# A change to a kernel

A Trainium2 kernel in raw Bass for eight cores. Each change is traced through the code before it is run; then its result is given, and at the end why.

## The inputs

From the reference program:

~~~python
kernel_name = 'mk_seq_postln_d1_jaxref_1024_2b0b7f'
~~~

The reference program's inputs, by name, type and shape, before any split over the cores:

~~~text
L0_attn_x: float32 [4, 4096, 1024]
L0_attn_W_in: float32 [1024, 3072]
L0_attn_b_in: float32 [3072]
L0_attn_k0: float32 [1, 1024, 128]
L0_attn_k1: float32 [1, 1024, 128]
L0_attn_gamma: float32 [1024]
L0_attn_beta: float32 [1024]
L0_attn_W_out: float32 [1024, 1024]
L0_attn_b_out: float32 [1024]
L0_ffn_norm1_w: float32 [1024]
L0_ffn_w1: float32 [4096, 1024]
L0_ffn_act_scale: float32 [1]
L0_ffn_act_bias: float32 [1]
L0_ffn_norm2_w: float32 [4096]
L0_ffn_w2: float32 [1024, 4096]
~~~

## The kernel

This version passes the check below. Parts that the changes do not touch are left out, as marked.

~~~python
import numpy as np
import ml_dtypes
import concourse.bass as bass
import concourse.mybir as mybir
from concourse.bass_utils import run_bass_kernel_spmd
F32 = mybir.dt.float32
BF16 = mybir.dt.bfloat16
F16 = mybir.dt.float16
F8 = mybir.dt.float8e4
OP = mybir.AluOpType
ACT = mybir.ActivationFunctionType
AX = mybir.AxisListType.X
BFnp = ml_dtypes.bfloat16
D = 1024
OPROJ = 3072
HID = 4096
KS = 128
TILE = 128
NHALO = 2
NT = 16
NALL = NHALO + NT
NWELEM = float(HID * D)
_TRIG_NAMES = ("wf1a", "wf1b", "wf2a", "wf2b", "winv1", "nwinv1", "winv2",
               "mc", "mi", "mb")
def _phase_pair(phase_int, sgn):
    P = np.mod(phase_int, 256).astype(np.int64)
    S = np.asarray(sgn, np.float64).copy()
    quarter = (P % 64 == 0)
    v0 = np.select([P == 0, P == 64, P == 128, P == 192], [0.0, 1.0, 0.0, -1.0])
    S = np.where(quarter, S * v0, S)
    P = np.where(quarter, 64, P)
    return P.astype(np.float32), S.astype(np.float32)
def _host_consts():
    N = 256
# ... lines 35 to 37 left out
    def put(name, phase, sgn):
        P, S = _phase_pair(phase, np.broadcast_to(np.asarray(sgn, np.float64),
                                                  P0.shape))
        c["P_" + name] = P
        c["SGN_" + name] = S
# ... lines 43 to 75 left out
_CONST_SPECS = (("trig_p", [128, 1280], BF16), ("trig_s", [128, 1280], BF16),
                ("ones_sq", [128, 128], F32))
_ENGS = ("tensor", "vector", "scalar", "gpsimd", "sync")
_DMA_LANES = {"DS": 12, "DQ": 12}
_SEMS = (("T", "V", "S", "Q")
         + tuple(f"DS{i}" for i in range(_DMA_LANES["DS"]))
         + tuple(f"DQ{i}" for i in range(_DMA_LANES["DQ"])))
_INC = {"tensor": "T", "vector": "V", "scalar": "S", "gpsimd": "Q"}
class Sch:
    def __init__(self):
        self.ops = {e: [] for e in _ENGS}
        self.cnt = {s: 0 for s in _SEMS}
        self.lane = {"DS": 0, "DQ": 0}
    @staticmethod
    def _flat(toks):
        out = []
        def rec(d):
            if not d:
                return
            if isinstance(d, tuple) and len(d) == 2 and isinstance(d[0], str):
                out.append(d)
                return
            for x in d:
                rec(x)
        rec(tuple(toks))
        return tuple(out)
    def op(self, eng, fn, after=(), inc=True):
        sem = _INC[eng] if inc else None
        if sem:
            self.cnt[sem] += 1
        self.ops[eng].append((fn, self._flat(after), sem, 1))
        return (sem, self.cnt[sem]) if sem else None
    def dma(self, eng, out, in_, after=(), **kw):
        q = "DQ" if eng == "gpsimd" else "DS"
        sem = f"{q}{self.lane[q]}"
        self.lane[q] = (self.lane[q] + 1) % _DMA_LANES[q]
        after = self._flat(after)
        if self.cnt[sem] > 0:
            after = after + ((sem, self.cnt[sem]),)
        self.cnt[sem] += 16
        self.ops[eng].append((lambda e: e.dma_start(out=out, in_=in_, **kw), after, sem, 16))
        return (sem, self.cnt[sem])
    def everything(self):
        return tuple((s, v) for s, v in self.cnt.items() if v > 0)
    def replay(self, eng_name, e, sems):
        waited = {}
        for fn, after, sem, by in self.ops[eng_name]:
# ... lines 123 to 136 left out
    def __init__(self, nc):
        self.nc = nc
        self.base = (nc.sbuf_base + 31) // 32 * 32
        self.total = nc.sbuf_top - self.base
        self.cur = 0
    def alloc(self, name, shape, dtype):
        per_part = int(np.prod(shape[1:])) * mybir.dt.size(dtype)
        off = (self.cur + 31) // 32 * 32
        self.cur = off + per_part
        assert self.cur <= self.total, \
            f"SBUF arena overflow at {name}: {self.cur} > {self.total}"
        return self.nc.alloc_sbuf_tensor_at(name, shape, dtype,
                                            offset=self.base + off)
def build_nc():
    nc = bass.Bass("TRN2", target_bir_lowering=False)
    dram = {}
    def din(name, shape, dtype=F32):
        dram[name] = nc.dram_tensor(name, shape, dtype, kind="ExternalInput").ap()
        return dram[name]
# ... lines 156 to 159 left out
    b_in = din("b_in", [1, OPROJ])
# ... lines 161 to 173 left out
    out_d = nc.dram_tensor("out", [NT * TILE, D], F32, kind="ExternalOutput").ap()
    sc_xp = nc.dram_tensor("sc_xp", [NT * TILE, D], BF16, kind="Internal").ap()
    ar = Arena(nc)
    A = ar.alloc
    ones_sq = A("ones_sq", [128, 128], F32)
    trig = A("trig", [128, 7 * 128], BF16)
    hm_s = A("hm_s", [128, NHALO], F32)
    cc = A("cc", [128, 4], F32)
    asab = A("asab", [128, 2], F32)
    wsum = [A(f"wsum{i}", [128, 32], F32) for i in range(2)]
    wq = [A(f"wq{i}", [128, 4], F32) for i in range(2)]
    ln = {p: A("ln" + p, [128, 5 * NALL], F32) for p in "12"}
    xp_t = [A("xp0", [128, D], BF16)]
    stat = A("stat", [128, 8 * NT], F32)
    ch = A("ch", [128, 8 * 2 * NT], F32)
    mv3 = A("mv3", [128, 5 * NT], F32)
    bnst = A("bnst", [128, 24], F32)
    ss2 = A("ss2", [128, 4 * NT], F32)
    am2 = A("am2", [128, 4 * NT], F32)
    stg = [A(f"stg{i}", [128, 1024], F32) for i in range(3)]
    stg7 = A("stg7", [128, 1024], F32)
    o_wq1 = ar.cur
    wq1 = A("wq1", [128, 8 * HID], F8)
    o_wq2 = ar.cur
    wq2a = A("wq2a", [128, 16 * D], F8)
    o_free = ar.cur
    Wg = [A(f"Wg{g}", [128, 8 * D], BF16) for g in range(3)]
    Wo = A("Wo", [128, 8 * D], BF16)
    o_K = ar.cur
    Ktab = [[A(f"K{k}{n}", [128, D], BF16) for n in "CIB"] for k in range(2)]
    o_beff = ar.cur
    beff = [A(f"beff{g}", [128, D], BF16) for g in range(3)]
    bo = A("bo", [128, D], BF16)
    o_xr = ar.cur
    xr = [A(f"xr{i}", [128, D], F32) for i in range(4)]
    o_xn = ar.cur
    xn = [A(f"xn{i}", [128, D], BF16) for i in range(2)]
    xnT = [A(f"xnT{i}", [128, D], BF16) for i in range(3)]
    o_v = ar.cur
    v_b = [A(f"v{i}", [128, D], BF16) for i in range(2)]
    x1_b = A("x1b", [128, D], BF16)
    o_x2 = ar.cur
    x2_b = A("x2b", [128, D], BF16)
    o_y1 = ar.cur
    y1 = [A(f"y1_{i}", [128, D], BF16) for i in range(2)]
    y2 = A("y2", [128, D], BF16)
    y2T = A("y2T", [128, D], BF16)
    Pb = [A(f"Pb{i}", [128, D], BF16) for i in range(4)]
    xpo = A("xpo", [128, D], BF16)
    ar.cur = o_wq1
    wst = [A(f"wst{i}", [128, D], F32) for i in range(8)]
    ar.cur = o_wq2
    stg += [A(f"stg{i}", [128, 1024], F32) for i in range(3, 7)] + [stg7]
    ar.cur = o_free + 8 * D * 2
    tg = [A(f"tg{i}", [128, 1280], BF16) for i in range(2)]
    tg += [A(f"tg{i}", [128, 1280], F32) for i in range(2, 5)]
    ar.cur = o_x2
    trigk = A("trigk", [128, 3 * 128], F32)
    gamma_s = A("gamma_s", [128, 8], F32)
    beta_s = A("beta_s", [128, 8], F32)
    assert ar.cur <= o_x2 + D * 2
    ar.cur = o_free
    wq2b = A("wq2b", [128, 16 * D], F8)
    ar.cur = o_free + 8 * D
    t1 = [A("t1_0", [128, D], F32)]
    sqj = [A("sqj0", [128, D], BF16)]
    q16 = [A("q16_0", [128, D], F16)]
    assert ar.cur == o_free + 8 * D * 2
    t1.append(A("t1_1", [128, D], F32))
    sqj.append(A("sqj1", [128, D], BF16))
    q16 += [A(f"q16_{i}", [128, D], F16) for i in (1, 2)]
    xp_t += [A(f"xp{i}", [128, D], BF16) for i in (1, 2)]
    xq2o = [A("xq2o0", [128, D], BF16)]
    assert ar.cur == o_free + 16 * D * 2
    nw2r = A("nw2r", [128, HID], BF16)
    xq2o.append(A("xq2o1", [128, D], BF16))
    xq1T1 = A("xq1T1", [128, D], BF16)
    assert ar.cur <= o_free + 24 * D * 2
    ar.cur = o_K
    t2f = {2: A("t2f2", [128, D], F32)}
    ar.cur = o_K + 3 * D * 2
    t2f[3] = A("t2f3", [128, D], F32)
    ar.cur = o_beff
    t2f[0], t2f[1] = (A(f"t2f{i}", [128, D], F32) for i in range(2))
    ar.cur = o_xr + 2 * D * 4
    r1s = [A(f"r1s{i}", [128, D], F32) for i in range(2)]
    ar.cur = o_xn
    xq1 = A("xq1", [128, D], BF16)
    xq1T = [A("xq1T0", [128, D], BF16), xq1T1]
    nw1r = A("nw1r", [128, D], BF16)
    ar.cur = o_v
    xq2T = [A(f"xq2T{i}", [128, D], BF16) for i in range(4)]
    assert ar.cur == o_y1
    out_t = A("outb", [128, D], F32)
    sch = Sch()
    op, dma = sch.op, sch.dma
    from contextlib import ExitStack
    ctx = ExitStack()
    ps = [ctx.enter_context(nc.psum_tensor(f"ps{i}", [128, 1024], F32)) for i in range(4)]
    sems = {s: ctx.enter_context(nc.semaphore("sem_" + s)) for s in _SEMS}
    free = {}
    F = free.get
    turn = [0, 1, 2, 3]
    def rot():
        i = turn.pop(0)
        turn.append(i)
        return i, F(f"ps{i}")
    def half(i, h):
        return ps[i][:, h * 512:(h + 1) * 512]
    def act(out, in_, func, after=(), **kw):
        return op("scalar", lambda e: e.activation(out, in_, func, **kw), after)
    def tt(out, a, b, o, after=()):
        return op("vector", lambda e: e.tensor_tensor(out, a, b, o), after)
    def ts(out, a, s1, s2, o0, o1=None, after=()):
        if o1 is None:
            return op("vector", lambda e: e.tensor_scalar(out, a, s1, None, o0), after)
        return op("vector", lambda e: e.tensor_scalar(out, a, s1, s2, o0, o1), after)
    def stt(out, a, s, b, o0, o1, after=()):
        return op("vector", lambda e: e.scalar_tensor_tensor(out, a, s, b, o0, o1), after)
    def table(sid, after=()):
        op("scalar", lambda e: e.add_instruction(mybir.InstLoadActFuncSet(
            name=nc.get_next_instruction_name(), act_func_set_id=sid, ins=[], outs=[])),
           after, inc=False)
    from concourse.hw_specs import get_activation_tables
    sin_set = log_set = None
    for _i, _funcs in enumerate(get_activation_tables(nc.m.arch).values()):
        fs = set(_funcs)
        if sin_set is None and ACT.Sin in fs:
            sin_set = _i
        if log_set is None and {ACT.Identity, ACT.Square, ACT.Relu, ACT.Abs, ACT.Sign,
                                ACT.Ln, ACT.Exp}.issubset(fs):
            log_set = _i
    MAGIC = 12582912.0
    tok_c = None
    for i, val in enumerate((1e-5, 1e-8, -MAGIC)):
        tok_c = op("vector", (lambda i, val: lambda e: e.memset(cc[:, i:i + 1], val))(i, val))
    eps5, eps8, nmagic = (cc[:, i:i + 1] for i in range(3))
    def xsrc(j):
        return x_halo[j * TILE:(j + 1) * TILE, :] if j < NHALO else \
            x_own[(j - NHALO) * TILE:(j - NHALO + 1) * TILE, :]
    tok_x, tok_ln1, tok_xn, tok_xnT, tok_xadd = {}, {}, {}, {}, {}
    tok_v, tok_x1, tok_x2, tok_y1, tok_y2, tok_y2T = {}, {}, {}, {}, {}, {}
    tok_r, tok_ln2, tok_st, out_ps = {}, {}, {}, {}
    def xload(j):
        tok_x[j] = dma("sync", xr[j % 4][:], xsrc(j), (F(f"xr{j % 4}"),))
    tok_tp = dma("sync", tg[0][:], dram["c_trig_p"])
    tok_ts = dma("sync", tg[1][:], dram["c_trig_s"])
    tok_bt = dma("sync", beta_s[:], beta_t)
    tok_gm = dma("sync", gamma_s[:], gamma_t)
    tok_kT = [dma("sync", stg[3 + k_][:], kT_d[k_]) for k_ in range(2)]
    xload(0)
    xload(1)
    tok_ones = dma("sync", ones_sq[:], dram["c_ones_sq"])
    acc = stg[5:8]
    tok_bin = []
    for g in range(3):
        z = op("vector", (lambda g: lambda e: e.memset(acc[g][:], 0.0))(g))
        tok_bin.append(dma("sync", acc[g][0:1, :], b_in[:, g * D:(g + 1) * D], (z,)))
    tok_hm = dma("sync", hm_s[:], hm)
    tok_wst = [None] * 24
    def wst_load(p, after=()):
        g, c = divmod(p, 8)
        tok_wst[p] = dma("gpsimd", wst[p % 8][:],
                         W_in[c * 128:(c + 1) * 128, g * D:(g + 1) * D], after)
    for p in range(8):
# ... lines 339 to 345 left out
    def trig_sin():
        tP, tA, tB, tC = (tg[i][:] for i in (0, 2, 3, 4))
        k = ts(tA, tP, _chi, None, OP.mult, after=(tok_tp,))
        k = stt(tB, tP, _clo, tA, OP.mult, OP.add, (k,))
        k = ts(tA, tP, 128.5, None, OP.is_gt, after=(k,))
        k = stt(tC, tA, -_thi, tB, OP.mult, OP.add, (k,))
        k = stt(tB, tA, -_tlo, tC, OP.mult, OP.add, (k,))
        tok_trig["s"] = act(tC, tB, ACT.Sin, (k,))
        table(log_set)
    def trig_signs():
        k = tok_trig["s"]
        tok_trig["k"] = tt(trigk[:], tg[4][:, 896:1280], tg[1][:, 896:1280], OP.mult, (k, tok_ts))
        tok_trig["f"] = tt(trig[:], tg[4][:, 0:896], tg[1][:, 0:896], OP.mult)
        free["tg"] = tok_trig["f"]
    wf = {n: trig[:, i * 128:(i + 1) * 128] for i, n in enumerate(_TRIG_NAMES[:7])}
    km = [trigk[:, i * 128:(i + 1) * 128] for i in range(3)]
    def rsqrt(tmp, dst, src, n, eps, after):
        a = act(tmp, src, ACT.Ln, (after, tok_c), scale=1.0 / n, bias=eps)
        return act(dst, tmp, ACT.Exp, (a,), scale=-0.5)
    def ln_stats(pre, j, buf, sink, after):
        nmu, sq, lv, rs, nmr = (ln[pre][:, 5 * j + i:5 * j + i + 1] for i in range(5))
        a = act(sink[:], buf[:], ACT.Identity, after, scale=-1.0 / D, accum_out=nmu)
        b = act(sink[:], buf[:], ACT.Square, (a,), bias=nmu, accum_out=sq)
        b = rsqrt(lv, rs, sq, D, eps5, b)
        return act(nmr, nmu, ACT.Identity, (b,), scale=rs)
    def ln_norm(pre, j, buf, dst, tok):
        rs, nmr = ln[pre][:, 5 * j + 3:5 * j + 4], ln[pre][:, 5 * j + 4:5 * j + 5]
        return act(dst[:], buf[:], ACT.Identity, (tok,), scale=rs, bias=nmr)
    def ln1(j):
        t = ln_stats("1", j, xr[j % 4], xn[j % 2], (tok_x[j], F(f"xn{j % 2}")))
        tok_xn[j] = ln_norm("1", j, xr[j % 4], xn[j % 2], t)
        if j < NHALO:
            free[f"xr{j % 4}"] = tok_xn[j]
        tok_xnT[j] = dma("sync", xnT[j % 3][:].rearrange("p (j r) -> p j r", j=8), xn[j % 2][:],
                         (tok_xn[j], F(f"xnT{j % 3}")), transpose=True)
        free[f"xn{j % 2}"] = tok_xnT[j]
    tok_wg = [None] * 3
    tok_beff = [None] * 3
    tok_cast, tok_acc = [None] * 24, [None] * 24
    def refill(p):
        if p + 8 < 24 and tok_cast[p] and tok_acc[p]:
            wst_load(p + 8, (tok_cast[p], tok_acc[p]))
    def cast(p):
        g, c = divmod(p, 8)
        tok_cast[p] = tok_wg[g] = act(
            Wg[g][:, c * D:(c + 1) * D], wst[p % 8][:], ACT.Identity,
            (tok_wst[p], tok_gm, F("tg") if g else None), scale=gamma_s[:, c:c + 1])
        refill(p)
    def beta_sum(p):
        g, c = divmod(p, 8)
        w = wst[p % 8]
        tok_acc[p] = stt(acc[g][:], w[:], beta_s[:, c:c + 1], acc[g][:], OP.mult, OP.add,
                         (tok_wst[p], tok_acc[p - 1] if c else (tok_bt, tok_bin[g])))
        refill(p)
    def bias(g):
        i, fr = rot()
        mm = None
        for h in range(2):
            mm = op("tensor", (lambda h: lambda e: e.matmul(
                half(i, h), ones_sq[:], acc[g][:, h * 512:(h + 1) * 512], start=True,
                stop=True))(h), (fr, tok_acc[8 * g + 7], tok_ones), inc=(h == 1))
        tok_beff[g] = act(beff[g][:], ps[i][:], ACT.Identity, (mm,))
        free[f"ps{i}"] = tok_beff[g]
        free[f"stg{5 + g}"] = mm
        if g == 2:
            free["wst"] = (tok_cast[23], tok_acc[23])
            free["x2"] = (tok_K[0], tok_K[1], tok_cast[23], tok_acc[23])
    tok_K = [None, None]
    def filter_part(k_, n):
        i, fr = rot()
        mm = None
        for h in range(2):
            mm = op("tensor", (lambda h: lambda e: e.matmul(
                half(i, h), km[n], stg[3 + k_][:, h * 512:(h + 1) * 512],
                start=True, stop=True))(h), (fr, tok_trig["k"], tok_kT[k_]), inc=(h == 1))
        tok_K[k_] = op("vector", lambda e: e.tensor_copy(Ktab[k_][n][:], ps[i][:]), (mm,))
        free[f"ps{i}"] = tok_K[k_]
        free[f"stg{3 + k_}"] = mm
    def project(j, g):
        i, fr = rot()
        mm = None
        for h in range(2):
            for c in range(8):
                mm = op("tensor", (lambda h, c: lambda e: e.matmul(
                    half(i, h), xnT[j % 3][:, c * 128:(c + 1) * 128],
                    Wg[g][:, c * D + h * 512:c * D + (h + 1) * 512],
                    start=(c == 0), stop=(c == 7)))(h, c),
                    (tok_xnT[j], tok_wg[g], fr) if h == 0 and c == 0 else (),
                    inc=(h == 1 and c == 7))
        if g == (2 if j >= 2 else j):
            free[f"xnT{j % 3}"] = mm
        return i, mm
    v_ps = {}
    def proj_v(j, out=True):
        v_ps[j] = project(j, 0)
        if j == NALL - 1:
            free["Wg0"] = free["sqj0"] = free["t1_0"] = free["q16_0"] = v_ps[j][1]
        if out:
            proj_v_out(j)
    def proj_v_out(j):
        i, mm = v_ps[j]
        dst = v_b[j % 2]
        t = tt(dst[:], ps[i][:], beff[0][:], OP.add, (mm, tok_beff[0], F(f"v{j % 2}")))
        free[f"ps{i}"] = t
        if j < NHALO:
            t = ts(dst[:], dst[:], hm_s[:, j:j + 1], None, OP.mult, after=(t, tok_hm))
        tok_v[j] = t
    def proj_gate(j, g):
        i, mm = project(j, g)
        dst = (x1_b, x2_b)[g - 1]
        t = tt(dst[:], ps[i][:], beff[g][:], OP.add, (mm, tok_beff[g], F(f"x{g}")))
        free[f"ps{i}"] = t
        (tok_x1, tok_x2)[g - 1][j] = t
        if j == NALL - 1:
            seam(g, mm, t)
    def conv_fwd(k_, prev, cur, tp, tc):
        banks = []
        for a, b in (("wf1a", "wf1b"), ("wf2a", "wf2b")):
            i, fr = rot()
            mm = None
            for h in range(2):
                s = slice(h * 512, (h + 1) * 512)
                op("tensor", (lambda a, i, h, s: lambda e: e.matmul(
                    half(i, h), wf[a], prev[:, s], start=True, stop=False))(a, i, h, s),
                    (fr, tp, tok_trig["f"]), inc=False)
                mm = op("tensor", (lambda b, i, h, s: lambda e: e.matmul(
                    half(i, h), wf[b], cur[:, s], start=False, stop=True))(b, i, h, s),
                    (tc,), inc=(h == 1))
            banks.append((i, mm))
        return banks
    def conv_prod(k_, banks):
        toks = []
        for n, (re, tab) in enumerate(((0, 0), (0, 1), (1, 1), (1, 2))):
            i, mm = banks[re]
            toks.append(tt(Pb[n][:], ps[i][:], Ktab[k_][tab][:], OP.mult,
                           (mm, tok_K[k_], F(f"Pb{n}"))))
            free[f"ps{i}"] = toks[-1]
        free[f"K{k_}"] = toks[-1]
        return toks
    def conv_inv(toks):
        i, fr = rot()
        mm = None
        for n, w in enumerate(("winv1", "winv2", "nwinv1", "winv2")):
            for h in range(2):
                s = slice(h * 512, (h + 1) * 512)
                mm = op("tensor", (lambda n, w, h, s: lambda e: e.matmul(
                    half(i, h), wf[w], Pb[n][:, s], start=(n == 0), stop=(n == 3),
                    skip_group_check=True))(n, w, h, s),
                    (fr, toks[n]), inc=(n == 3 and h == 1))
        for n in range(4):
            free[f"Pb{n}"] = mm
        return i, mm
    def gate1(j, i, mm):
        tok_y1[j] = tt(y1[j % 2][:], ps[i][:], x1_b[:], OP.mult,
                       (mm, tok_x1[j], F(f"y1_{j % 2}")))
        free[f"ps{i}"] = tok_y1[j]
        free["x1"] = tok_y1[j]
    def gate2(j, i, mm):
        tok_y2[j] = tt(y2[:], ps[i][:], x2_b[:], OP.mult, (mm, tok_x2[j], F("y2")))
        free[f"ps{i}"] = tok_y2[j]
        free["x2"] = tok_y2[j]
        tok_y2T[j] = dma("sync", y2T[:].rearrange("p (j r) -> p j r", j=8), y2[:],
                         (tok_y2[j], F("y2T")), transpose=True)
        free["y2"] = tok_y2T[j]
    def project_out(j):
        i, fr = rot()
        mm = None
        for h in range(2):
            for c in range(8):
                mm = op("tensor", (lambda h, c: lambda e: e.matmul(
                    half(i, h), y2T[:, c * 128:(c + 1) * 128],
                    Wo[:, c * D + h * 512:c * D + (h + 1) * 512],
                    start=(c == 0), stop=(c == 7)))(h, c),
                    (tok_y2T[j], tok_wo, fr) if h == 0 and c == 0 else (),
                    inc=(h == 1 and c == 7))
        free["y2T"] = mm
        out_ps[j] = (i, mm)
    def residual(j):
        i, mm = out_ps[j]
        b = xr[j % 4]
        tok_r[j] = stt(b[:], b[:], 2.0, ps[i][:], OP.mult, OP.add, (mm, tok_xadd[j]))
        free[f"ps{i}"] = tok_r[j]
    def w_piece(w, n):
        if w == 0:
            c, dc = divmod(n, 8)
            return (w1_t[dc * 128:(dc + 1) * 128, c * 1024:(c + 1) * 1024],
                    wq1[:, dc * HID + c * 1024:dc * HID + (c + 1) * 1024])
        return (w2_t[n * 128:(n + 1) * 128, :],
                (wq2a, wq2b)[n // 16][:, (n % 16) * D:(n % 16 + 1) * D])
    jobs = [("sum", 0, n) for n in range(32)] + [("sum", 1, n) for n in range(8)]
    for n in range(24):
        jobs += [("round", 0, n), ("sum", 1, 8 + n)]
    jobs += [("round", 0, n) for n in range(24, 32)]
    jobs += [("round", 1, n) for n in range(32)]
    jbuf = [k % 8 for k in range(96)]
    for n in range(32):
        may = [0, 1, 2, 7] + [b for b in (4, 5, 6) if n < 4 * (b - 3)]
        jbuf.append(min(may, key=lambda b: max([-1] + [k for k, x in enumerate(jbuf) if x == b])))
    jnext = [None] * 128
    first = []
    seen = {}
    for k_, b_ in enumerate(jbuf):
        if b_ in seen:
            jnext[seen[b_]] = k_
        else:
            first.append(k_)
        seen[b_] = k_
    jload = [None] * 128
    tok_wsum = [[None] * 32, [None] * 32]
    tok_wqd = {}
    tok_scale = [None, None]
    njob = [0]
    def job_load(k_):
        kind, w, n = jobs[k_]
        b = jbuf[k_]
        jload[k_] = dma("gpsimd", stg[b][:], w_piece(w, n)[0], (F(f"stg{b}"),))
    tok_u = {}
    def whole(k_):
        kind, w, n = jobs[k_]
        if kind == "round" and k_ not in tok_u:
            assert tok_scale[w]
            b = stg[jbuf[k_]]
            tok_u[k_] = op("gpsimd", lambda e: e.tensor_scalar(
                b[:], b[:], wq[w][:, 1:2], MAGIC, OP.mult, OP.add), (jload[k_], tok_scale[w]))
    def work(count):
        for k_ in range(njob[0], min(128, njob[0] + count)):
            kind, w, n = jobs[k_]
            b = stg[jbuf[k_]]
            whole(k_)
            if k_ + 1 < 128:
                whole(k_ + 1)
            if kind == "sum":
                t = act(b[:], b[:], ACT.Abs, (jload[k_],), accum_out=wsum[w][:, n:n + 1])
                tok_wsum[w][n] = t
            else:
                dst = w_piece(w, n)[1]
                over = free["wst"] if w == 0 else F(f"stg{3 + n // 4}") if n < 16 else \
                    free["Wg0"] if n < 24 else free["q1_0"]
                t = act(dst, b[:], ACT.Sign, (tok_u[k_], tok_c, over), bias=nmagic,
                        saturate=False)
                tok_wqd[w, n] = t
            free[f"stg{jbuf[k_]}"] = t
            if jnext[k_] is not None:
                job_load(jnext[k_])
        njob[0] = min(128, njob[0] + count)
    def mean_a(w):
        free[f"tot{w}"] = op("vector", lambda e: e.reduce_sum(
            wq[w][:, 0:1], wsum[w][:], axis=AX), tuple(tok_wsum[w]))
    def mean_b(w):
        i, fr = rot()
        mm = op("tensor", lambda e: e.matmul(ps[i][:, 0:1], ones_sq[:], wq[w][:, 0:1],
                                             start=True, stop=True), (fr, free[f"tot{w}"]))
        t = ts(wq[w][:, 2:3], ps[i][:, 0:1], 1.0 / NWELEM, 1e-5, OP.mult, OP.max, (mm,))
        free[f"ps{i}"] = t
        tok_scale[w] = op("vector", lambda e: e.reciprocal(wq[w][:, 1:2], wq[w][:, 2:3]), (t,))
    def wdone(w):
        return tuple(tok_wqd[w, n] for n in range(32))
    def col(buf, n, t, i):
        return buf[:, n * t + i:n * t + i + 1]
    def round_to(dst, src, m_col, toks, h=None):
        if h is None:
            h = 1 + n16[0] % 2
            n16[0] += 1
        a = ts(q16[h][:], src, m_col, 1536.0, OP.mult, OP.add, (toks, F(f"q16_{h}")))
        free[f"q16_{h}"] = b = ts(dst[0][:], q16[h][:], -1536.0, None, OP.add,
                                  after=(a, F(dst[1])))
        return a, b
    def scales(t, pre, amax, w, rs_tok, amax_tok):
        lv, rs, c, ic, m, kk = (col(ch, 8, 2 * t + pre, i) for i in range(6))
        cts = ts(c, amax, rs, 1e-5, OP.mult, OP.max, (rs_tok, amax_tok))
        a = op("vector", lambda e: e.reciprocal(ic, c), (cts,))
        tm = ts(m, ic, rs, 127.0, OP.mult, OP.mult, (a,))
        tk = ts(kk, c, wq[w][:, 2:3], 1.0 / 127.0, OP.mult, OP.mult)
        return {"m": m, "tm": tm, "k": kk, "tk": tk}
# ... lines 620 to 622 left out
    def xp_load(t):
        U[t] = {"ld": dma("sync", xp_t[t % 3][:], sc_xp[t * TILE:(t + 1) * TILE, :],
                          (F(f"xp{t % 3}"), tok_st[t + NHALO]))}
    def quant1_act(t):
        d = U[t]
        k = min(t, 1)
        ss = col(stat, 8, t, 0)
        d["sq"] = free[f"sqj{k}"] = act(sqj[k][:], xp_t[t % 3][:], ACT.Square,
                                        (d["ld"], F(f"sqj{k}")), accum_out=ss)
        d["rs"] = rsqrt(col(ch, 8, 2 * t, 0), col(ch, 8, 2 * t, 1), ss, D, eps8, d["sq"])
    def quant1_dve(t):
        d = U[t]
        k = min(t, 1)
        am = col(stat, 8, t, 1)
        b = tt(t1[k][:], xp_t[t % 3][:], nw1r[:], OP.mult, (d["ld"], tok_nw1[0], F(f"t1_{k}")))
        c = op("vector", lambda e: e.reduce_max(am, t1[k][:], axis=AX,
                                                apply_absolute_value=True), (b,))
        d.update(scales(t, 0, am, 0, d["rs"], c))
        free[f"t1_{k}"], q = round_to((xq1, "xq1"), t1[k][:], d["m"], (d["tm"], b),
                                      0 if t == 0 else None)
        if t == 0:
            free["q1_0"] = (d["sq"], q)
        d["xT"] = dma("sync", xq1T[t % 2][:].rearrange("p (j r) -> p j r", j=8), xq1[:],
                      (q, F(f"xq1T{t % 2}")), transpose=True)
        free["xq1"] = d["xT"]
    def quant1(t):
        quant1_act(t)
        quant1_dve(t)
    def up_mm(t, c, i):
        d = U[t]
        mm = None
        for h in range(2):
            for dc in range(8):
                o = dc * HID + c * 1024 + h * 512
                mm = op("tensor", (lambda dc, h, o: lambda e: e.matmul(
                    half(i, h), xq1T[t % 2][:, dc * 128:(dc + 1) * 128], wq1[:, o:o + 512],
                    start=(dc == 0), stop=(dc == 7)))(dc, h, o),
                    (d["xT"], F(f"ps{i}"), wdone(0) if t == 0 and c == 0 else None)
                    if h == 0 and dc == 0 else (), inc=(h == 1 and dc == 7))
        if c == 3:
            free[f"xq1T{t % 2}"] = mm
        d[c] = (i, mm)
    def up_act(t, c):
        d = U[t]
        i, mm = d[c]
        r = r1s[c % 2]
        free[f"ps{i}"] = a = act(r[:], ps[i][:], ACT.Relu, (mm, d["tk"], F(f"r1s{c % 2}")),
                                 scale=d["k"])
        a = act(r[:], r[:], ACT.Square, (a,))
        a = act(t2f[c][:], r[:], ACT.Identity, (a, tok_as, tok_ab, F(f"t2f{c}")),
                scale=asab[:, 0:1], bias=asab[:, 1:2])
        a = act(sqj[1][:], t2f[c][:], ACT.Square, (a, F("sqj1")), accum_out=col(ss2, 4, t, c))
        free["sqj1"] = a
        d["a", c] = a
    def up_dve(t, c):
        a = U[t]["a", c]
        b = tt(t2f[c][:], t2f[c][:], nw2r[:, c * 1024:(c + 1) * 1024], OP.mult, (a, tok_nw2[0]))
        m = op("vector", lambda e: e.reduce_max(col(am2, 4, t, c), t2f[c][:], axis=AX,
                                                apply_absolute_value=True), (b,))
        e_ = Dn.setdefault(t, {"ss": [], "t": [], "am": [], "xT": []})
        e_["ss"].append(a)
        e_["t"].append(b)
        e_["am"].append(m)
    def up(t, c, i):
        up_mm(t, c, i)
        up_act(t, c)
        up_dve(t, c)
    def quant2(t):
        d = Dn[t]
        ss, am = col(stat, 8, t, 2), col(stat, 8, t, 3)
        a = op("vector", lambda e: e.reduce_sum(ss, ss2[:, 4 * t:4 * t + 4], axis=AX),
               tuple(d["ss"]))
        b = op("vector", lambda e: e.reduce_max(am, am2[:, 4 * t:4 * t + 4], axis=AX),
               tuple(d["am"]))
        a = rsqrt(col(ch, 8, 2 * t + 1, 0), col(ch, 8, 2 * t + 1, 1), ss, HID, eps8, a)
        d.update(scales(t, 1, am, 1, a, b))
    def round2(t, c):
        d = Dn[t]
        o = xq2o[c % 2]
        free[f"t2f{c}"], q = round_to((o, f"xq2o{c % 2}"), t2f[c][:], d["m"], (d["tm"], d["t"][c]))
        x = dma("sync", xq2T[c][:].rearrange("p (j r) -> p j r", j=8), o[:],
                (q, F(f"xq2T{c}")), transpose=True)
        free[f"xq2o{c % 2}"] = x
        d["xT"].append(x)
    def down(t, c):
        i = 2 + t % 2
        d = Dn[t]
        mm = None
        for h in range(2):
            for q in range(8):
                n = c * 8 + q
                o = (n % 16) * D + h * 512
                mm = op("tensor", (lambda q, n, h, o: lambda e: e.matmul(
# ... lines 716 to 718 left out
                    (d["xT"][c], F(f"ps{i}") if c == 0 else None, wdone(1) if t == 0 else None)
                    if h == 0 and q == 0 else (), inc=(h == 1 and q == 7))
        free[f"xq2T{c}"] = mm
        d["mm"] = mm
    def add_stats(t):
        d = Dn[t]
        i = 2 + t % 2
        a = stt(out_t[:], ps[i][:], d["k"], xp_t[t % 3][:], OP.mult, OP.add,
                (d["mm"], d["tk"], F("outb")))
        free[f"ps{i}"] = a
        free[f"xp{t % 3}"] = a
        bs = bnst[:, 12 * (t % 2):12 * (t % 2) + 12]
        for h in range(2):
            b = op("vector", (lambda h: lambda e: e.bn_stats(
                bs[:, h * 6:(h + 1) * 6], out_t[:, h * 512:(h + 1) * 512]))(h), (a,))
        b = op("vector", lambda e: e.bn_aggr(mv3[:, 5 * t:5 * t + 2], bs), (b,))
        d["mv"] = ts(mv3[:, 5 * t:5 * t + 1], mv3[:, 5 * t:5 * t + 1], -1.0, None, OP.mult,
                     after=(b,))
    def norm(t):
        nmu, var, lv, rs, nmr = (col(mv3, 5, t, i) for i in range(5))
        a = rsqrt(lv, rs, var, 1, eps5, Dn[t]["mv"])
        a = act(nmr, nmu, ACT.Identity, (a,), scale=rs)
        a = act(out_t[:], out_t[:], ACT.Identity, (a,), bias=nmr, scale=rs)
        free["outb"] = dma("sync", out_d[t * TILE:(t + 1) * TILE, :], out_t[:], (a,))
    def seam(g, mm, t):
        for b in (("t1_1", "sqj1", "q16_1", "q16_2", "xp1", "xp2", "xq2o0") if g == 1 else
                  ("xq2o1", "xq1T1")):
            free[b] = mm
        if g == 2:
            tok_nw2.append(dma("gpsimd", nw2r[:], nw2_r[0, :].partition_broadcast(128), (mm,)))
            free["t2f0"] = free["t2f1"] = (t, tok_xadd[NALL - 1])
    def ln2(j):
        t = ln_stats("2", j, xr[j % 4], xpo, (tok_r[j], F("xpo")))
        t = ln_norm("2", j, xr[j % 4], xpo, t)
        free[f"xr{j % 4}"] = t
        if j + 4 < NALL:
            xload(j + 4)
        tok_st[j] = dma("sync", sc_xp[(j - NHALO) * TILE:(j - NHALO + 1) * TILE, :], xpo[:], (t,))
        free["xpo"] = tok_st[j]
    def first_fwd(i):
        f1 = conv_fwd(0, v_b[(i - 1) % 2], v_b[i % 2], tok_v[i - 1], tok_v[i])
        free[f"v{(i + 1) % 2}"] = free["v"] = f1[1][1]
        return conv_prod(0, f1)
    def first_inv(i, p1):
        gate1(i, *conv_inv(p1))
    def bias_out(j):
        tok_xadd[j] = op("gpsimd", lambda e: e.tensor_tensor(
            xr[j % 4][:], xr[j % 4][:], bo[:], OP.add), (tok_xn[j], tok_boh))
    def step(i, w_a=0, w_b=0, mean=None):
        c2 = NHALO <= i - 1 < NALL
        c1 = i < NALL
        if c2:
            f2 = conv_fwd(1, y1[(i - 2) % 2], y1[(i - 1) % 2], tok_y1[i - 2], tok_y1[i - 1])
            free[f"y1_{i % 2}"] = f2[1][1]
        if i < NALL and NHALO <= i - 2:
            residual(i - 2)
        if mean is not None:
            mean_a(mean)
        if c2:
            p2 = conv_prod(1, f2)
        if i >= NALL and i - 2 < NALL:
            if i == NALL:
                up_dve(0, 0)
            residual(i - 2)
        if c1:
            proj_gate(i, 1)
        if i == NALL - 2:
            xp_load(0)
            tok_nw1.append(dma("gpsimd", nw1r[:], nw1_r[0, :].partition_broadcast(128),
                               (F("xnT0"),)))
        if i == NALL - 1:
            xp_load(1)
        if mean is not None:
            mean_b(mean)
        if i == NALL:
            up_mm(0, 1, rot()[0])
        if c2:
            gate2(i - 1, *conv_inv(p2))
        if i == NALL:
            quant1_dve(1)
            free["r1s1"] = F("xr3")
            free["t2f3"] = F("K1")
            up_act(0, 1)
            up_dve(0, 1)
            up_mm(0, 2, rot()[0])
            up_mm(0, 3, rot()[0])
        if NHALO <= i - 2 < NALL:
            ln2(i - 2)
        elif i == 3:
            xload(5)
        if i == NALL - 1:
            quant1_act(1)
        work(w_a)
        if i + 2 < NALL:
            ln1(i + 2)
        if c1:
            proj_gate(i, 2)
            p1 = first_fwd(i)
        if i + 1 < NALL:
            proj_v(i + 1)
        elif i == NALL - 1:
            free["r1s0"] = F("xr2")
            free["t2f2"] = F("K0")
            up_mm(0, 0, rot()[0])
            up_act(0, 0)
        if i == NALL - 2:
            quant1_act(0)
        work(w_b)
        if c1:
            first_inv(i, p1)
        if i + 1 < NALL:
            bias_out(i + 1)
        if i == NALL - 2:
            quant1_dve(0)
        elif i == NALL:
            up_act(0, 2)
            up_act(0, 3)
            up_dve(0, 2)
            up_dve(0, 3)
        if c2:
            project_out(i - 1)
    tok_nw1 = []
    def both(*ps_):
        for p in ps_:
            cast(p)
            beta_sum(p)
    table(sin_set)
# ... lines 846 to 849 left out
    beta_sum(1)
    trig_signs()
    filter_part(0, 0)
    both(2)
    filter_part(0, 1)
    ln1(0)
    both(3)
    filter_part(0, 2)
    both(4)
    filter_part(1, 0)
    ln1(1)
    both(5)
    filter_part(1, 1)
    both(6)
    filter_part(1, 2)
    both(7)
    xload(2)
    xload(3)
    proj_v(0, False)
    proj_v(1, False)
    bias(0)
    both(8, 9)
    proj_v_out(0)
    proj_v_out(1)
    both(10)
    ln1(2)
    both(11, 12)
    p1 = first_fwd(1)
    xload(4)
    both(13, 14)
    proj_v(2)
    both(15)
    ln1(3)
    bias(1)
    proj_gate(1, 1)
    both(16, 17)
    first_inv(1, p1)
    proj_gate(2, 1)
    both(18, 19)
    p1 = first_fwd(2)
    both(20, 21)
    proj_v(3)
    both(22, 23)
    ln1(4)
    first_inv(2, p1)
    for k_ in first[:4]:
        job_load(k_)
    tok_bo = dma("gpsimd", bo[:], b_out[0, :].partition_broadcast(128))
    tok_as = dma("sync", asab[:, 0:1], as_i[0, :].partition_broadcast(128))
    tok_ab = dma("sync", asab[:, 1:2], ab_i[0, :].partition_broadcast(128))
    tok_wo = tuple(dma("gpsimd", Wo[:, c * D:(c + 1) * D], W_out[c * 128:(c + 1) * 128, :])
                   for c in range(8))
    bias(2)
    proj_gate(2, 2)
    work(4)
    tok_boh = ts(bo[:], bo[:], 0.5, None, OP.mult, after=(tok_bo,))
    bias_out(2)
    bias_out(3)
    for k_ in first[4:]:
        job_load(k_)
    done_sum = [False, False]
    for i in range(3, NALL + 2):
        mean = None
        for w, last in ((0, 31), (1, 87)):
            if njob[0] > last and not done_sum[w]:
                mean, done_sum[w] = w, True
        if i <= 15:
            step(i, *((6, 2) if mean is None else (3, 5)), mean)
        elif i == 16:
            step(i, 4, 6, mean)
        elif i == 17:
            step(i, 3, 4, mean)
        elif i == 18:
            step(i, 3, 0, mean)
        else:
            step(i, 0, 0, mean)
    assert njob[0] == 128 and all(done_sum)
    for c in range(2):
        free[f"xq2T{c}"] = free["v"]
    free["xq2T2"], free["xq2T3"] = free["x1"], free["x2"]
    free["outb"] = (F("y1_0"), F("y1_1"))
    for s in range(1, NT + 2):
# ... lines 932 to 937 left out
            add_stats(o)
        if t + 1 < NT:
            xp_load(t + 1)
        if t < NT:
            up(t, 0, 0)
            up(t, 1, 1)
        if 0 <= o < NT:
            norm(o)
        if 0 <= p < NT:
            down(p, 0)
            round2(p, 3)
        if t + 1 < NT:
            quant1(t + 1)
# ... lines 951 to 960 left out
    with nc.Block() as block:
        @block.sync
        def _(e):
            sch.replay("sync", e, sems)
            for s, v in final:
                e.wait_ge(sems[s], v)
        @block.tensor
        def _(e):
            sch.replay("tensor", e, sems)
        @block.vector
        def _(e):
            sch.replay("vector", e, sems)
        @block.scalar
        def _(e):
            sch.replay("scalar", e, sems)
        @block.gpsimd
        def _(e):
            sch.replay("gpsimd", e, sems)
    ctx.close()
    return nc
def kernel(L0_attn_x, L0_attn_W_in, L0_attn_b_in, L0_attn_k0, L0_attn_k1,
# ... lines 982 to 985 left out
    B, T, _ = x.shape
# ... lines 987 to 1032 left out
~~~

## The check

Each version is built for the chip and then run in the instruction-level simulator with its race detector on. The run must end, and the outputs must be finite and agree with the reference within bounds. A version can fail by a data race, a semaphore race, a deadlock, NaN or inf, wrong values, a read of memory that it has not written, or a refusal by the build. The simulator fills memory that was never written with NaN and refuses most reads of bytes that still belong to an earlier tile.

## Change 1, to the kernel above

~~~diff
--- before.py
+++ after.py
@@ -191,7 +191,6 @@
     ss2 = A("ss2", [128, 4 * NT], F32)
     am2 = A("am2", [128, 4 * NT], F32)
     stg = [A(f"stg{i}", [128, 1024], F32) for i in range(3)]
-    stg7 = A("stg7", [128, 1024], F32)
     o_wq1 = ar.cur
     wq1 = A("wq1", [128, 8 * HID], F8)
     o_wq2 = ar.cur
@@ -205,7 +204,7 @@
     beff = [A(f"beff{g}", [128, D], BF16) for g in range(3)]
     bo = A("bo", [128, D], BF16)
     o_xr = ar.cur
-    xr = [A(f"xr{i}", [128, D], F32) for i in range(4)]
+    xr = [A(f"xr{i}", [128, D], F32) for i in range(5)]
     o_xn = ar.cur
     xn = [A(f"xn{i}", [128, D], BF16) for i in range(2)]
     xnT = [A(f"xnT{i}", [128, D], BF16) for i in range(3)]
@@ -223,7 +222,7 @@
     ar.cur = o_wq1
     wst = [A(f"wst{i}", [128, D], F32) for i in range(8)]
     ar.cur = o_wq2
-    stg += [A(f"stg{i}", [128, 1024], F32) for i in range(3, 7)] + [stg7]
+    stg += [A(f"stg{i}", [128, 1024], F32) for i in range(3, 7)]
     ar.cur = o_free + 8 * D * 2
     tg = [A(f"tg{i}", [128, 1280], BF16) for i in range(2)]
     tg += [A(f"tg{i}", [128, 1280], F32) for i in range(2, 5)]
@@ -255,8 +254,12 @@
     t2f[3] = A("t2f3", [128, D], F32)
     ar.cur = o_beff
     t2f[0], t2f[1] = (A(f"t2f{i}", [128, D], F32) for i in range(2))
-    ar.cur = o_xr + 2 * D * 4
-    r1s = [A(f"r1s{i}", [128, D], F32) for i in range(2)]
+    r1s = []
+    for i, k in enumerate((4, 0)):
+        ar.cur = o_xr + k * D * 4
+        r1s.append(A(f"r1s{i}", [128, D], F32))
+    ar.cur = o_xr + 3 * D * 4
+    stg.append(A("stg7", [128, 1024], F32))
     ar.cur = o_xn
     xq1 = A("xq1", [128, D], BF16)
     xq1T = [A("xq1T0", [128, D], BF16), xq1T1]
@@ -315,20 +318,20 @@
     tok_v, tok_x1, tok_x2, tok_y1, tok_y2, tok_y2T = {}, {}, {}, {}, {}, {}
     tok_r, tok_ln2, tok_st, out_ps = {}, {}, {}, {}
     def xload(j):
-        tok_x[j] = dma("sync", xr[j % 4][:], xsrc(j), (F(f"xr{j % 4}"),))
-    tok_tp = dma("sync", tg[0][:], dram["c_trig_p"])
-    tok_ts = dma("sync", tg[1][:], dram["c_trig_s"])
+        tok_x[j] = dma("sync", xr[j % 5][:], xsrc(j), (F(f"xr{j % 5}"),))
     tok_bt = dma("sync", beta_s[:], beta_t)
     tok_gm = dma("sync", gamma_s[:], gamma_t)
+    tok_tp = dma("sync", tg[0][:], dram["c_trig_p"])
+    acc = (stg[0], stg[5], stg[6])
+    tok_bin = []
+    for g in range(3):
+        z = op("vector", (lambda g: lambda e: e.memset(acc[g][:], 0.0))(g))
+        tok_bin.append(dma("sync", acc[g][0:1, :], b_in[:, g * D:(g + 1) * D], (z,)))
+    tok_ts = dma("sync", tg[1][:], dram["c_trig_s"])
     tok_kT = [dma("sync", stg[3 + k_][:], kT_d[k_]) for k_ in range(2)]
     xload(0)
     xload(1)
     tok_ones = dma("sync", ones_sq[:], dram["c_ones_sq"])
-    acc = stg[5:8]
-    tok_bin = []
-    for g in range(3):
-        z = op("vector", (lambda g: lambda e: e.memset(acc[g][:], 0.0))(g))
-        tok_bin.append(dma("sync", acc[g][0:1, :], b_in[:, g * D:(g + 1) * D], (z,)))
     tok_hm = dma("sync", hm_s[:], hm)
     tok_wst = [None] * 24
     def wst_load(p, after=()):
@@ -362,21 +365,25 @@
     def rsqrt(tmp, dst, src, n, eps, after):
         a = act(tmp, src, ACT.Ln, (after, tok_c), scale=1.0 / n, bias=eps)
         return act(dst, tmp, ACT.Exp, (a,), scale=-0.5)
-    def ln_stats(pre, j, buf, sink, after):
+    def ln_parts(pre, j, buf, dst, sink, after):
         nmu, sq, lv, rs, nmr = (ln[pre][:, 5 * j + i:5 * j + i + 1] for i in range(5))
         a = act(sink[:], buf[:], ACT.Identity, after, scale=-1.0 / D, accum_out=nmu)
+        yield
         b = act(sink[:], buf[:], ACT.Square, (a,), bias=nmu, accum_out=sq)
+        yield
         b = rsqrt(lv, rs, sq, D, eps5, b)
-        return act(nmr, nmu, ACT.Identity, (b,), scale=rs)
-    def ln_norm(pre, j, buf, dst, tok):
-        rs, nmr = ln[pre][:, 5 * j + 3:5 * j + 4], ln[pre][:, 5 * j + 4:5 * j + 5]
-        return act(dst[:], buf[:], ACT.Identity, (tok,), scale=rs, bias=nmr)
-    def ln1(j):
-        t = ln_stats("1", j, xr[j % 4], xn[j % 2], (tok_x[j], F(f"xn{j % 2}")))
-        tok_xn[j] = ln_norm("1", j, xr[j % 4], xn[j % 2], t)
+        b = act(nmr, nmu, ACT.Identity, (b,), scale=rs)
+        yield act(dst[:], buf[:], ACT.Identity, (b,), scale=rs, bias=nmr)
+    def ln1(j, between=(0, 0)):
+        x, n, T = xr[j % 5], xn[j % 2], xnT[j % 3]
+        parts = ln_parts("1", j, x, n, n, (tok_x[j], F(f"xn{j % 2}")))
+        for k in between:
+            next(parts)
+            work(k)
+        tok_xn[j] = next(parts)
         if j < NHALO:
-            free[f"xr{j % 4}"] = tok_xn[j]
-        tok_xnT[j] = dma("sync", xnT[j % 3][:].rearrange("p (j r) -> p j r", j=8), xn[j % 2][:],
+            free[f"xr{j % 5}"] = tok_xn[j]
+        tok_xnT[j] = dma("sync", T[:].rearrange("p (j r) -> p j r", j=8), n[:],
                          (tok_xn[j], F(f"xnT{j % 3}")), transpose=True)
         free[f"xn{j % 2}"] = tok_xnT[j]
     tok_wg = [None] * 3
@@ -406,7 +413,7 @@
                 stop=True))(h), (fr, tok_acc[8 * g + 7], tok_ones), inc=(h == 1))
         tok_beff[g] = act(beff[g][:], ps[i][:], ACT.Identity, (mm,))
         free[f"ps{i}"] = tok_beff[g]
-        free[f"stg{5 + g}"] = mm
+        free[f"stg{(0, 5, 6)[g]}"] = mm
         if g == 2:
             free["wst"] = (tok_cast[23], tok_acc[23])
             free["x2"] = (tok_K[0], tok_K[1], tok_cast[23], tok_acc[23])
@@ -418,7 +425,7 @@
             mm = op("tensor", (lambda h: lambda e: e.matmul(
                 half(i, h), km[n], stg[3 + k_][:, h * 512:(h + 1) * 512],
                 start=True, stop=True))(h), (fr, tok_trig["k"], tok_kT[k_]), inc=(h == 1))
-        tok_K[k_] = op("vector", lambda e: e.tensor_copy(Ktab[k_][n][:], ps[i][:]), (mm,))
+        tok_K[k_] = act(Ktab[k_][n][:], ps[i][:], ACT.Identity, (mm,))
         free[f"ps{i}"] = tok_K[k_]
         free[f"stg{3 + k_}"] = mm
     def project(j, g):
@@ -522,7 +529,7 @@
         out_ps[j] = (i, mm)
     def residual(j):
         i, mm = out_ps[j]
-        b = xr[j % 4]
+        b = xr[j % 5]
         tok_r[j] = stt(b[:], b[:], 2.0, ps[i][:], OP.mult, OP.add, (mm, tok_xadd[j]))
         free[f"ps{i}"] = tok_r[j]
     def w_piece(w, n):
@@ -537,9 +544,10 @@
         jobs += [("round", 0, n), ("sum", 1, 8 + n)]
     jobs += [("round", 0, n) for n in range(24, 32)]
     jobs += [("round", 1, n) for n in range(32)]
-    jbuf = [k % 8 for k in range(96)]
+    ring = (1, 2, 3, 4, 0, 5, 6)
+    jbuf = [ring[k % 7] for k in range(96)]
     for n in range(32):
-        may = [0, 1, 2, 7] + [b for b in (4, 5, 6) if n < 4 * (b - 3)]
+        may = [0, 1, 2] + ([7] if n >= 16 else []) + [b for b in (4, 5, 6) if n < 4 * (b - 3)]
         jbuf.append(min(may, key=lambda b: max([-1] + [k for k, x in enumerate(jbuf) if x == b])))
     jnext = [None] * 128
     first = []
@@ -747,12 +755,15 @@
         if g == 2:
             tok_nw2.append(dma("gpsimd", nw2r[:], nw2_r[0, :].partition_broadcast(128), (mm,)))
             free["t2f0"] = free["t2f1"] = (t, tok_xadd[NALL - 1])
-    def ln2(j):
-        t = ln_stats("2", j, xr[j % 4], xpo, (tok_r[j], F("xpo")))
-        t = ln_norm("2", j, xr[j % 4], xpo, t)
-        free[f"xr{j % 4}"] = t
-        if j + 4 < NALL:
-            xload(j + 4)
+    def ln2(j, between=(0, 0)):
+        b = xr[j % 5]
+        parts = ln_parts("2", j, b, xpo, xpo, (tok_r[j], F("xpo")))
+        for k in between:
+            next(parts)
+            work(k)
+        free[f"xr{j % 5}"] = t = next(parts)
+        if j + 5 < NALL:
+            xload(j + 5)
         tok_st[j] = dma("sync", sc_xp[(j - NHALO) * TILE:(j - NHALO + 1) * TILE, :], xpo[:], (t,))
         free["xpo"] = tok_st[j]
     def first_fwd(i):
@@ -763,80 +774,81 @@
         gate1(i, *conv_inv(p1))
     def bias_out(j):
         tok_xadd[j] = op("gpsimd", lambda e: e.tensor_tensor(
-            xr[j % 4][:], xr[j % 4][:], bo[:], OP.add), (tok_xn[j], tok_boh))
-    def step(i, w_a=0, w_b=0, mean=None):
-        c2 = NHALO <= i - 1 < NALL
-        c1 = i < NALL
-        if c2:
-            f2 = conv_fwd(1, y1[(i - 2) % 2], y1[(i - 1) % 2], tok_y1[i - 2], tok_y1[i - 1])
-            free[f"y1_{i % 2}"] = f2[1][1]
-        if i < NALL and NHALO <= i - 2:
+            xr[j % 5][:], xr[j % 5][:], bo[:], OP.add), (tok_xn[j], tok_boh))
+    def step(i, mean=None):
+        f2 = conv_fwd(1, y1[(i - 2) % 2], y1[(i - 1) % 2], tok_y1[i - 2], tok_y1[i - 1])
+        free[f"y1_{i % 2}"] = f2[1][1]
+        if NHALO <= i - 2:
             residual(i - 2)
         if mean is not None:
             mean_a(mean)
-        if c2:
-            p2 = conv_prod(1, f2)
-        if i >= NALL and i - 2 < NALL:
-            if i == NALL:
-                up_dve(0, 0)
-            residual(i - 2)
-        if c1:
-            proj_gate(i, 1)
+        p2 = conv_prod(1, f2)
+        proj_gate(i, 1)
+        if mean is not None:
+            mean_b(mean)
         if i == NALL - 2:
             xp_load(0)
             tok_nw1.append(dma("gpsimd", nw1r[:], nw1_r[0, :].partition_broadcast(128),
                                (F("xnT0"),)))
+            free["stg7"] = F("xr3")
         if i == NALL - 1:
             xp_load(1)
-        if mean is not None:
-            mean_b(mean)
-        if i == NALL:
-            up_mm(0, 1, rot()[0])
-        if c2:
-            gate2(i - 1, *conv_inv(p2))
-        if i == NALL:
-            quant1_dve(1)
-            free["r1s1"] = F("xr3")
-            free["t2f3"] = F("K1")
-            up_act(0, 1)
-            up_dve(0, 1)
-            up_mm(0, 2, rot()[0])
-            up_mm(0, 3, rot()[0])
-        if NHALO <= i - 2 < NALL:
-            ln2(i - 2)
-        elif i == 3:
-            xload(5)
-        if i == NALL - 1:
-            quant1_act(1)
-        work(w_a)
+        gate2(i - 1, *conv_inv(p2))
+        if NHALO <= i - 2:
+            ln2(i - 2, (1, 1))
+        else:
+            work(2)
+        work(2)
         if i + 2 < NALL:
-            ln1(i + 2)
-        if c1:
-            proj_gate(i, 2)
-            p1 = first_fwd(i)
+            ln1(i + 2, (1, 1))
+        proj_gate(i, 2)
+        p1 = first_fwd(i)
         if i + 1 < NALL:
             proj_v(i + 1)
-        elif i == NALL - 1:
-            free["r1s0"] = F("xr2")
+            if i == NALL - 2:
+                quant1_act(0)
+                for k_ in first_late:
+                    job_load(k_)
+                work(6)
+            else:
+                work(2)
+        else:
+            free["r1s0"] = F("xr4")
+            free["r1s1"] = F("xr0")
             free["t2f2"] = F("K0")
             up_mm(0, 0, rot()[0])
+            quant1_act(1)
             up_act(0, 0)
-        if i == NALL - 2:
-            quant1_act(0)
-        work(w_b)
-        if c1:
-            first_inv(i, p1)
+            work(3)
+        first_inv(i, p1)
         if i + 1 < NALL:
             bias_out(i + 1)
         if i == NALL - 2:
             quant1_dve(0)
-        elif i == NALL:
-            up_act(0, 2)
-            up_act(0, 3)
-            up_dve(0, 2)
-            up_dve(0, 3)
-        if c2:
-            project_out(i - 1)
+        project_out(i - 1)
+    def last_step():
+        i = NALL
+        f2 = conv_fwd(1, y1[(i - 2) % 2], y1[(i - 1) % 2], tok_y1[i - 2], tok_y1[i - 1])
+        free[f"y1_{i % 2}"] = f2[1][1]
+        residual(i - 2)
+        p2 = conv_prod(1, f2)
+        free["t2f3"] = F("K1")
+        up_mm(0, 1, rot()[0])
+        up_act(0, 1)
+        gate2(i - 1, *conv_inv(p2))
+        quant1_dve(1)
+        up_dve(0, 0)
+        ln2(i - 2)
+        up_mm(0, 2, rot()[0])
+        up_act(0, 2)
+        up_dve(0, 1)
+        up_mm(0, 3, rot()[0])
+        up_act(0, 3)
+        project_out(i - 1)
+        work(3)
+        residual(i - 1)
+        up_dve(0, 2)
+        up_dve(0, 3)
     tok_nw1 = []
     def both(*ps_):
         for p in ps_:
@@ -853,45 +865,47 @@
     both(2)
     filter_part(0, 1)
     ln1(0)
+    xload(2)
     both(3)
     filter_part(0, 2)
     both(4)
     filter_part(1, 0)
     ln1(1)
+    xload(3)
     both(5)
     filter_part(1, 1)
     both(6)
     filter_part(1, 2)
     both(7)
-    xload(2)
-    xload(3)
     proj_v(0, False)
     proj_v(1, False)
     bias(0)
-    both(8, 9)
+    both(8)
     proj_v_out(0)
     proj_v_out(1)
-    both(10)
+    both(9)
     ln1(2)
-    both(11, 12)
+    xload(4)
+    both(10, 11)
     p1 = first_fwd(1)
-    xload(4)
-    both(13, 14)
+    both(12, 13)
     proj_v(2)
-    both(15)
     ln1(3)
+    xload(5)
+    xload(6)
+    both(14, 15)
     bias(1)
     proj_gate(1, 1)
     both(16, 17)
     first_inv(1, p1)
     proj_gate(2, 1)
     both(18, 19)
+    ln1(4)
     p1 = first_fwd(2)
     both(20, 21)
     proj_v(3)
+    first_inv(2, p1)
     both(22, 23)
-    ln1(4)
-    first_inv(2, p1)
     for k_ in first[:4]:
         job_load(k_)
     tok_bo = dma("gpsimd", bo[:], b_out[0, :].partition_broadcast(128))
@@ -905,24 +919,17 @@
     tok_boh = ts(bo[:], bo[:], 0.5, None, OP.mult, after=(tok_bo,))
     bias_out(2)
     bias_out(3)
-    for k_ in first[4:]:
+    first_late = [k_ for k_ in first if jbuf[k_] == 7]
+    for k_ in [k_ for k_ in first[4:] if k_ not in first_late]:
         job_load(k_)
     done_sum = [False, False]
-    for i in range(3, NALL + 2):
+    for i in range(3, NALL):
         mean = None
         for w, last in ((0, 31), (1, 87)):
             if njob[0] > last and not done_sum[w]:
                 mean, done_sum[w] = w, True
-        if i <= 15:
-            step(i, *((6, 2) if mean is None else (3, 5)), mean)
-        elif i == 16:
-            step(i, 4, 6, mean)
-        elif i == 17:
-            step(i, 3, 4, mean)
-        elif i == 18:
-            step(i, 3, 0, mean)
-        else:
-            step(i, 0, 0, mean)
+        step(i, mean)
+    last_step()
     assert njob[0] == 128 and all(done_sum)
     for c in range(2):
         free[f"xq2T{c}"] = free["v"]
@@ -941,6 +948,8 @@
         if t < NT:
             up(t, 0, 0)
             up(t, 1, 1)
+        if s == 1:
+            ln2(NALL - 1)
         if 0 <= o < NT:
             norm(o)
         if 0 <= p < NT:
~~~

### Trace

1. Hunks in order.
 - The arena drops `stg7` (4096 B) from the head and adds a fifth `xr` (4096 B). `stg` at `o_wq2` becomes stg3..6, `r1s` moves onto xr4 and xr0, and `stg7` now lies on xr3.
 - Early DMAs are reordered and `acc = (stg[0], stg[5], stg[6])`.
 - `ln_parts` becomes a generator, so `ln1` and `ln2` can run `work(k)` between parts.
 - `tok_K` moves to ScalarE.
 - `jbuf` uses a ring of seven, with buffer 7 allowed only for `n >= 16`.
 - `ln2` reloads `j + 5`. `step` has fixed work counts, and `last_step` is new.
 - The prologue order changes. `first_late` splits off the first job of buffer 7. `ln2(NALL - 1)` moves to s == 1.

2. Space. −4096 at the head and +4096 at `xr` leave the total unchanged. stg3..6 take 16384 B, exactly wq2a's 16*1024. `stg.append` makes index 7, since 3 + 4 = 7 entries come first. The sum closes.

3. Are the accumulators clean? Each `acc[g]` is memset, then row 0 is loaded after `z`, and `beta_sum` waits on `tok_bin[g]`. `bias` sets `free[f"stg{(0, 5, 6)[g]}"] = mm`. The first four jobs use ring entries 1, 2, 3, 4. stg3 and stg4 are freed by `filter_part`, and stg1 and stg2 are unused until then. Jobs 4, 5, 6 (stg0, stg5, stg6) load after `bias(2)`, so their `F` finds the matmul. Nothing is wrong here.

4. Filter tables on ScalarE. `act(Ktab..., ps[i], ACT.Identity, (mm,))` reads PSUM fp32 and writes bf16 SBUF, which is legal for that engine. Readers wait on `tok_K[k_]`, and `free["x2"]` holds both. Later tokens of the in-order scalar queue cover the earlier ones.

5. Is every x tile loaded before its `ln1`? The prologue loads 0..6. xload(5) and xload(6) wait on `tok_xn[0]` and `tok_xn[1]`, set in `ln1(0)` and `ln1(1)`. `ln2(2)` at step 4 loads 7, which `ln1(7)` reads at step 5. A middle trip, `ln2(8)` at step 10, loads 13. The last, `ln2(12)` at step 14, loads 17 for `ln1(17)` at step 15. All 18 are covered.

6. Overlays on `xr`.
 - r1s0 is xr4. Its last tile is 14, with `ln2(14)` at step 16, and `free["r1s0"] = F("xr4")` is taken at step 17.
 - r1s1 is xr0. Its last tile is 15, with `ln2(15)` earlier in step 17, and the `F` is read after it.
 - stg7 is xr3. Its last tile is 13, with `ln2(13)` at step 15, and `free["stg7"] = F("xr3")` is set in step 16.
 - Tiles 16 and 17 sit in xr1 and xr2, which nothing overlays.

 The old owners are released correctly.

7. PSUM rotation. `project_out(i-1)` leaves one bank pair pending. `conv_fwd` takes two more, then `residual` records the free before any further `rot()`. In `last_step`, each `up_mm` has its `up_act` before the pending count can reach four, and `project_out(17)` is followed by `residual(17)`. No stale `F(ps)` appears.

8. Job counts.
 - `work(4)` in the prologue gives 4.
 - Step 3 does 2 + 2 + 2 (`ln1`) + 2 = 8. Steps 4..15 do 2 (`ln2`) + 2 + 2 + 2 = 8.
 - After step 15, njob = 4 + 13*8 = 108.
 - Step 16 does 2 + 2 + 6 = 10, giving 118. Step 17 does 2 + 2 + 3 = 7, giving 125. `last_step` adds 3, giving 128, so the assert holds.

9. Are the scales in time? At the start of step 7 njob = 36 > 31, so mean 0 runs before `whole(40)`. At the start of step 14 njob = 92 > 87, so mean 1 runs before `whole(96)`. `up_mm(0, 0)` in step 17 sees njob = 122 ≥ 96, so `wdone(0)` is complete.

10. Which job first takes buffer 7? Round-1 jobs start at index 96, so n = 16 is job 112. `may` is [0, 1, 2, 7]: for b = 6, 16 < 12 is false. Buffer 7 was never used, so its key is −1 and the minimum picks it. Thus `jbuf[112] == 7` and `first_late == [112]`. No `jnext` leads to job 112, so its only load is the `for k_ in first_late: job_load(k_)` in step 16, after `proj_v(17)`.

11. Is job 112 touched before that load? Step 16 starts with njob = 108. `ln2(14, (1, 1))` runs k = 108 and 109. The following `work(2)` runs k = 110 and 111. Inside `work`, each trip does `whole(k_)` and then `if k_ + 1 < 128: whole(k_ + 1)`. At k_ = 111 this is `whole(112)`. Its kind is "round", it is not in `tok_u`, and `tok_scale[1]` is set, so the assert passes. The op goes out as a GpSimd `tensor_scalar` on `b[:]` in place, with waits `(jload[112], tok_scale[1])`. `jload[112]` is still None at that point, and `_flat` drops None through `if not d: return`. The op therefore waits for the scale only and rewrites stale xr3 contents.

12. What follows on the same bytes? After `ln2(14)`, `work(2)`, `proj_gate(16, 2)`, `first_fwd(16)`, `proj_v(17)` and `quant1_act(0)`, `job_load(112)` queues a gpsimd DMA into stg7. It waits on `F("stg7")`, the scalar token of `ln2(13)`, plus its own lane's earlier count. Neither names `tok_u[112]`. Issue after the `tensor_scalar` on the Pool queue is not completion: the Trainium skill's GPSIMD engine page says completion gates whatever waits on an instruction's semaphore and does not hold back the next Pool instruction. The DMA write and the in-place op are unordered.

13. Does the consumer cover it? `work(6)` then runs k_ = 112. `whole(112)` is skipped because `tok_u[112]` exists. The Sign activation waits on `(tok_u[k_], tok_c, over)`, with `over = free["Wg0"]`, the matmul of `proj_v(17)`. None of these is the DMA's semaphore, and the token that `job_load` returned goes only into `jload[112]`, which nothing reads any more. ScalarE reads all of stg7 while the DMA may be writing it. Had the load won, the weights would lack scale and magic offset; had it lost, they would be quantised from activations.

14. Could unseen text rescue this? `replay` is partly left out, but the waits it can issue come from the `after` tuples, and the needed pair is in none of them. An extra `work` in the omitted prologue lines is not visible, and the printed counts already sum to exactly 128.

15. Remaining places. Job 113 and later have `jnext` loads, since buffers 0, 1, 2 are in use and buffer 7 is first taken by job 112. `free["q1_0"]` is set at the end of step 16, before job 120 in step 17. `t2f2` and `t2f3` take K0 and K1 after their last products. These hold.

16. Weighing. The one fault is the lookahead `whole(112)` running before the late load of buffer 7. It is fixed by the program's issue order and leaves unordered pairs on stg7, among them Pool op against DMA, and DMA against ScalarE read. The bytes were written earlier as xr3, so no NaN is expected there. Wrong w2 weights would follow, but the race detector should speak first. The forecast is a data race.

Verdict before the run: it fails with a data race (chance of passing: 4 in 100).

### Result

The version read memory that it had not written, or went out of bounds.

~~~text
RuntimeError: Attempt to read data for sbuf tensor stg7_143 (id: 106) accessed memory that's potentially conflicting with
  - xr3_83 (line 148, 
~~~

## Trying a fix

Step 11 found it: `whole(112)` runs at job 111, before `job_load(112)`, so the GpSimd op reads `stg7` over `xr3` bytes, exactly the two tensors named (143 and 83 are name suffixes). The message is cut after line 148. Loading where `free["stg7"]` is set keeps the lookahead.

~~~diff
--- before.py
+++ after.py
@@ -792,4 +792,6 @@
                                (F("xnT0"),)))
             free["stg7"] = F("xr3")
+            for k_ in first_late:
+                job_load(k_)
         if i == NALL - 1:
             xp_load(1)
@@ -808,6 +810,4 @@
             if i == NALL - 2:
                 quant1_act(0)
-                for k_ in first_late:
-                    job_load(k_)
                 work(6)
             else:
~~~

The load of job 112 now precedes `ln2(14)` and every `work` of step 16, so `whole(112)` finds `jload[112]` and waits for it. The load still waits for `ln2(13)`, the last reader of xr3, issued in step 15, so no cycle arises. Job counts and space stay as they were; only the GpSimd DMA lanes shift. The remaining risk is a fault in the reordered `last_step` or the tail that this stop hid. Chance of passing: 86 in 100.

The patched version passed the check.

The pass confirms that issuing the load before `whole(112)` removes the refused read, and that the rest builds and agrees with the reference; the patched version was not run on a chip. The patch cures the fault: the Pool op now takes a real `jload[112]`. Late loading and the lookahead both stay. `whole` still accepts a load token of None, so a check there would guard later edits. The printed message gives no instruction. That the GpSimd op is the reader follows from the code: it is the first access under the name `stg7`, and the Sign activation of job 112 waits on `tok_u[112]`.

## Why change 1 failed

The deciding rule is the stated check's refusal to read bytes that still belong to an earlier tile. `_flat` drops a None token, so nothing in the Pool op's waits could expose the missing load. Before the change `stg7` had memory of its own, stood in the ring of eight, and was first loaded before the loop over `step`.

A chip would be harmed (not run): the code scales stale x, then an unordered DMA overwrites it while the Sign activation waits on `tok_u[112]` but not on that load.

The trace in hindsight. Steps 10 to 13 reached the cause; step 16 chose the wrong class. It said "The bytes were written earlier as xr3, so no NaN is expected there" and that "the race detector should speak first". It passed over the other way in which the check flags such bytes, the refusal of a read of an earlier tile's bytes. With `A("stg7", ...)` replaced at the head by an allocation at `o_xr + 3 * D * 4`, and no write under that name before `whole(112)`, that refusal needs no particular timing. The DMA that makes the race is issued only later on the same queue, so the read should have been ranked first.

The job totals (108, 118, 125, 128), the means at steps 7 and 14, and the first use of buffer 7 at job 112 hold on recounting. The two races on stg7 that the trace named share this cause, and the patched version has neither: its Pool op waits for the load, and the Sign activation waits for the Pool op.

To carry over. When a staging buffer is overlaid on another tensor and loaded late, find its first access including any lookahead such as `whole(k_ + 1)`, and check that the load is issued before it and its token is not None. If it is not, and the load comes only later on the same queue, the in-place op's read under the new name of bytes last written under the old one comes ahead of any race with the later load.
